# A change to a kernel

A Trainium2 kernel in Tile for eight cores. Each change is traced through the code before it is run; then its result is given, and at the end why.

## The inputs

From the reference program:

~~~python
kernel_name = 'mk_early_fusion_d1_tok_img1024_r4_79979d'
~~~

The reference program's inputs, by name, type and shape, before any split over the cores:

~~~text
x: bfloat16 [16, 3, 96, 96]
txt: bfloat16 [16, 77, 256]
L0_tok_W: bfloat16 [768, 256]
L0_tok_b: bfloat16 [256]
L0_tok_cls_token: bfloat16 [1, 1, 256]
L0_tok_pos_embedding: bfloat16 [1, 37, 256]
L0_tok_gamma: bfloat16 [256]
L0_tok_beta: bfloat16 [256]
L0_attn_W_dq: bfloat16 [128, 256]
L0_attn_W_uq: bfloat16 [256, 128]
L0_attn_W_dkv: bfloat16 [128, 256]
L0_attn_W_uk: bfloat16 [256, 128]
L0_attn_W_uv: bfloat16 [256, 128]
L0_attn_W_o: bfloat16 [256, 256]
L0_ffn_w_gate: bfloat16 [1024, 256]
L0_ffn_w_up: bfloat16 [1024, 256]
L0_ffn_w_down: bfloat16 [256, 1024]
~~~

## The kernel

This version passes the check below.

~~~python
from contextlib import ExitStack
import ml_dtypes
import numpy as np
import concourse.bass as bass
import concourse.tile as tile
from concourse import mybir
from concourse.libnrt import (
    PhysicalAddress,
    get_dma_mask_from_physical,
    logical_to_physical_core_id,
)
F32 = mybir.dt.float32
BF = mybir.dt.bfloat16
HF = mybir.dt.float16
ALU = mybir.AluOpType
ACT = mybir.ActivationFunctionType
AX = mybir.AxisListType
T = 114
E = 256
NH = 16
MAGIC = 1536.0
GROUPS = [list(range(8))]
CORE8 = ("core_a", "core_b", "hbm")
def input_shard_spec():
    return {
        "x": (CORE8, None, None, None),
        "txt": (CORE8, None, None),
        "L0_ffn_w_gate": (CORE8, None),
        "L0_ffn_w_up": (CORE8, None),
        "L0_ffn_w_down": (None, CORE8),
    }
NC_ = 128 + 5 * T
def _positions():
    p0 = np.arange(T)
    p1 = p0.copy()
    p1[:64] = np.arange(64) + 37
    p1[64:101] = np.arange(37)
    return p0, p1
def _consts():
    c = np.zeros((128, NC_), np.float32)
    c[:, :128] = np.eye(128)
    for b, pos in enumerate(_positions()):
        ok = pos[None, :] <= pos[:, None]
        m = np.where(ok, 0.0, -1e30)
        o = 128 + T + 2 * T * b
        c[:T, o : o + T] = m
        c[:T, o + T : o + 2 * T] = m.T
    o = 128
    for i in range(36):
        for r in (1 + i, 65 + i):
            c[i + 1, o + r] = 1
            c[37, o + r] = 1
    for r in (0, 64):
        c[0, o + r] = 1
        c[38, o + r] = 1
    return c.astype(ml_dtypes.bfloat16)
def kernel(tc, ins, outs):
    nc = tc.nc
    out = outs[0]
    W = ins["L0_tok_W"]
    cst_dram = nc.inline_tensor(_consts(), name="cst")
    ET = mybir.EngineType
    with (
        ExitStack() as stack,
        tc.sbuf_pool(name="sb", bufs=1) as sb,
        tc.psum_pool(name="pa", bufs=1) as pa,
    ):
        S = [pa.tile([128, 512], F32, name="S%d" % i) for i in range(4)]
        Q = [pa.tile([128, 512], F32, name="Q%d" % i) for i in range(2)]
        G = [pa.tile([128, 512], F32, name="G%d" % i) for i in range(2)]
        def st_(shape, dt, name):
            return sb.tile(shape, dt, name=name)
        def mm(out, lhsT, rhs, start=True, stop=True):
            nc.tensor.matmul(out, lhsT, rhs, start=start, stop=stop, skip_group_check=True)
        manual = stack.enter_context(ExitStack())
        manual.enter_context(tc.manual_schedule(engines={ET.PE, ET.Activation, ET.DVE, ET.Pool}))
        warm = st_([128, 512], BF, "warm")
        nc.vector.memset(warm[:], 0.0)
        xr = st_([72, 768], BF, "xr")
        nc.sync.dma_start(out=xr[:], in_=ins["x"].rearrange("b c (r p) w -> (b c r) (p w)", p=8))
        cst = st_([128, NC_], BF, "cst")
        nc.scalar.dma_start(out=cst[:, 0 : 128 + T], in_=cst_dram[:, 0 : 128 + T])
        wt = st_([128, 6, E], BF, "wt")
        Wv = W.rearrange("(n q) e -> q n e", q=128)
        nc.sync.dma_start(out=wt[:, 0:3, :], in_=Wv[:, 0:3, :])
        nc.sync.dma_start(out=wt[:, 3:6, :], in_=Wv[:, 3:6, :])
        pbc = st_([39, E], BF, "pbc")
        nc.scalar.dma_start(out=pbc[0:37, :], in_=ins["L0_tok_pos_embedding"][0, :, :])
        nc.gpsimd.dma_start(out=pbc[37:38, :], in_=ins["L0_tok_b"][:].unsqueeze(0))
        nc.gpsimd.dma_start(out=pbc[38:39, :], in_=ins["L0_tok_cls_token"][0, :, :])
        gam = st_([T, E], BF, "gam")
        nc.gpsimd.dma_start(out=gam[:], in_=ins["L0_tok_gamma"][:].partition_broadcast(T))
        tx = st_([T, 2, E], BF, "tx")
        beta = ins["L0_tok_beta"][:]
        txt = ins["txt"]
        fw = st_([128, 3, E], BF, "fw")
        nc.gpsimd.dma_start(out=tx[0:37, 0, :], in_=beta.partition_broadcast(37))
        nc.gpsimd.dma_start(out=fw[:, 0, :], in_=ins["L0_ffn_w_gate"][:, :])
        nc.gpsimd.dma_start(out=tx[64:101, 1, :], in_=beta.partition_broadcast(37))
        nc.gpsimd.dma_start(out=fw[:, 1, :], in_=ins["L0_ffn_w_up"][:, :])
        nc.gpsimd.dma_start(
            out=fw[:, 2, :].rearrange("p (a i) -> p a i", a=2),
            in_=ins["L0_ffn_w_down"].rearrange("(a p) i -> p a i", p=128),
        )
        wuq = st_([128, 2, 128], BF, "wuq")
        nc.sync.dma_start(out=wuq[:], in_=ins["L0_attn_W_uq"].rearrange("(a p) l -> p a l", p=128))
        wdq = st_([128, E], BF, "wdq")
        nc.sync.dma_start(out=wdq[:], in_=ins["L0_attn_W_dq"][:, :])
        nc.scalar.dma_start(out=tx[37:T, 0, :], in_=txt[0, :, :])
        nc.scalar.dma_start(out=tx[0:64, 1, :], in_=txt[1, 0:64, :])
        nc.sync.dma_start(out=tx[101:T, 1, :], in_=txt[1, 64:77, :])
        wuk = st_([128, 2, 128], BF, "wuk")
        nc.sync.dma_start(out=wuk[:], in_=ins["L0_attn_W_uk"].rearrange("(a p) l -> p a l", p=128))
        wdkv = st_([128, E], BF, "wdkv")
        nc.sync.dma_start(out=wdkv[:], in_=ins["L0_attn_W_dkv"][:, :])
        wo = st_([128, 2, E], BF, "wo")
        nc.sync.dma_start(out=wo[:], in_=ins["L0_attn_W_o"].rearrange("(a p) j -> p a j", p=128))
        nc.sync.dma_start(out=cst[:, 128 + T :], in_=cst_dram[:, 128 + T :])
        wuv = st_([128, 2, 128], BF, "wuv")
        nc.gpsimd.dma_start(out=wuv[:], in_=ins["L0_attn_W_uv"].rearrange("(a p) l -> p a l", p=128))
        nc.scalar.preload_act_table_set("natural_log_exp_and_others")
        ident = cst[:, 0:128]
        sel = cst[0:39, 128 : 128 + T]
        o = 128 + T
        maskq = [cst[0:T, o + 2 * T * b : o + 2 * T * b + T] for b in range(2)]
        maskt = [cst[0:T, o + 2 * T * b + T : o + 2 * T * b + 2 * T] for b in range(2)]
        eps = st_([128, 1], F32, "eps")
        nc.vector.memset(eps[:], 1e-5)
        neghalf = st_([128, 1], F32, "neghalf")
        nc.vector.memset(neghalf[:], -0.5)
        onesf = st_([128, 128], F32, "onesf")
        nc.vector.memset(onesf[:], 1.0)
        mq = st_([128, 2, NH, 32], HF, "mq")
        mk = st_([128, 2, NH, 32], HF, "mk")
        xT = st_([128, 12, 37], BF, "xT")
        nc.vector.memset(xT[:, :, 0:1], 0.0)
        nc.vector.memset(mq[:], 0.0)
        nc.vector.memset(mk[:], 0.0)
        negm = [st_([T, NH, 32], BF, "negm%d" % b) for b in range(2)]
        va = [st_([T, NH, 17], HF, "va%d" % b) for b in range(2)]
        for b in range(2):
            nc.vector.memset(negm[b][:], 0.0)
            nc.vector.memset(va[b][:, :, 16:17], 1.0)
        tall = st_([128, 8, 3], F32, "tall")
        wall = [st_([128, 8, E], BF, "wall%d" % t) for t in range(3)]
        oall = [st_([T, 8, n], BF, "oall%d" % i) for i, n in enumerate((E, E))]
        for t in oall:
            nc.gpsimd.memset(t[:], 0.0)
        cc = stack.enter_context(
            tc.collective(replica_groups=GROUPS, shared_outs=[t[:] for t in (tall, *wall, *oall)], sems=6)
        )
        fill = Q[0]
        def fillers(n, cols=512):
            for _ in range(n):
                mm(fill[:, 0:cols], warm[:, 0:128], warm[:, 0:cols])
        def fillers2(n, bank):
            for _ in range(n):
                mm(bank[:], warm[:, 0:128], warm[:])
        fillers(5)
        xr2 = st_([72, 6, 8, 16], BF, "xr2")
        nc.vector.tensor_copy(out=xr2[:], in_=xr[:].rearrange("q (p v s) -> q v p s", p=8, v=6))
        for v in range(6):
            mm(
                S[v // 3][:, 72 * (v % 3) : 72 * (v % 3) + 72], xr2[:, v].rearrange("q p s -> q (p s)"),
                ident[0:72, 0:72].rearrange("p (r h) -> p h r", h=2),
            )
        fillers(1)
        for k in range(2):
            nc.vector.tensor_copy(
                out=xT[:, :, 1:].rearrange("p q (r v) -> p q r v", v=6)[:, :, :, 3 * k : 3 * k + 3],
                in_=S[k][:, 0:216].rearrange("p (v q r) -> p q r v", v=3, r=6),
            )
        mm(S[2][0:T, 0:E], sel, pbc[:], True, False)
        for n in range(6):
            c, hf = n // 2, n % 2
            for b in range(2):
                mm(
                    S[2][64 * b : 64 * b + 37, 0:E], xT[:, 6 * hf + 3 * b + c, :],
                    wt[:, n, :], False, n == 5,
                )
        bsel = st_([T, 2], F32, "bsel")
        for b in range(2):
            nc.vector.tensor_reduce(
                out=bsel[:, b : b + 1], in_=ident[0:T, 64 * b : 64 * b + 37], axis=AX.X, op=ALU.add
            )
        nc.vector.tensor_scalar(
            out=bsel[:], in0=bsel[:], scalar1=1e4, scalar2=1e4, op0=ALU.mult, op1=ALU.subtract
        )
        kone = st_([128, 1], F32, "kone")
        nc.vector.tensor_reduce(
            out=kone[:], in_=ident.rearrange("p (i r) -> p i r", r=32)[:, :, 16:17], axis=AX.XY, op=ALU.add
        )
        identh = st_([128, 128], HF, "identh")
        nc.vector.tensor_copy(out=identh[:], in_=ident)
        part = st_([128, 3], F32, "part")
        def absum(i):
            nc.vector.tensor_reduce(
                out=part[:, i : i + 1], in_=fw[:, i, :], axis=AX.X, op=ALU.add, apply_absolute_value=True
            )
        absum(0)
        wuqT = st_([128, E], BF, "wuqT")
        pu_ = G[0]
        for a in range(2):
            mm(pu_[:, 128 * a : 128 * a + 128], wuq[:, a, :], ident)
        nc.scalar.copy(out=wuqT[:], in_=pu_[:, 0:E])
        fillers(1)
        pB = G[1]
        mqT = st_([128, 2, E], HF, "mqT")
        for jb in range(2):
            mm(pB[:, 256 * jb : 256 * jb + 256], wuqT[:, 128 * jb : 128 * jb + 128], wdq[:])
        pA = G[0]
        for cb in range(2):
            mm(pA[:, 256 * cb : 256 * cb + 256], wdq[:, 128 * cb : 128 * cb + 128], wuqT[:])
        wT = st_([128, 3, E], BF, "wT")
        pfw = Q[1]
        def fw_t(i):
            for a in range(2):
                mm(
                    pfw[:, 256 * (i % 2) + 128 * a : 256 * (i % 2) + 128 * a + 128],
                    fw[:, i, 128 * a : 128 * a + 128], ident,
                )
        fillers(1)
        fw_t(0)
        fw_t(1)
        fillers(1)
        h = st_([T, 2, E], F32, "h")
        st0 = st_([T, 6], F32, "st0")
        nc.vector.bn_stats(out=st0[:], in_=S[2][0:T, 0:E])
        mv0 = st_([T, 2], F32, "mv0")
        nc.vector.bn_aggr(out=mv0[:], in_=st0[:])
        t0 = st_([T, E], F32, "t0")
        nc.vector.scalar_tensor_tensor(
            out=t0[:], in0=S[2][0:T, 0:E], scalar=mv0[:, 0:1], in1=gam[:], op0=ALU.subtract, op1=ALU.mult
        )
        rb = st_([T, 2], F32, "rb")
        ln0 = st_([T, 1], F32, "ln0")
        nc.scalar.activation(out=ln0[:], in_=mv0[:, 1:2], func=ACT.Ln, bias=eps[0:T, :])
        def rstd0(b):
            nc.scalar.activation(
                out=rb[:, b : b + 1], in_=ln0[:], func=ACT.Exp, scale=-0.5, bias=bsel[:, b : b + 1]
            )
        rstd0(0)
        nc.scalar.copy(out=mqT[:].rearrange("p k e -> p (k e)"), in_=pB[:])
        rstd0(1)
        x1 = [st_([T, E], HF, "x1%d" % b) for b in range(2)]
        m1 = [st_([T, 2], F32, "m1%d" % b) for b in range(2)]
        s1 = [st_([T, 6], F32, "s1%d" % b) for b in range(2)]
        r1, ln1 = [None, None], [None, None]
        x1T = [st_([128, 2, T], HF, "x1T%d" % b) for b in range(2)]
        def blend(b):
            nc.vector.scalar_tensor_tensor(
                out=h[:, b, :], in0=t0[:], scalar=rb[:, b : b + 1], in1=tx[:, b, :], op0=ALU.mult, op1=ALU.add
            )
        def stats(b):
            nc.vector.bn_stats(out=s1[b][:], in_=h[:, b, :])
            nc.vector.bn_aggr(out=m1[b][:], in_=s1[b][:])
        def rstd1(b):
            ln1[b] = st_([T, 1], F32, "ln1%d" % b)
            r1[b] = st_([T, 1], F32, "r1%d" % b)
            nc.scalar.activation(out=ln1[b][:], in_=m1[b][:, 1:2], func=ACT.Ln, bias=eps[0:T, :])
        def rstd1_exp(b):
            nc.scalar.activation(out=r1[b][:], in_=ln1[b][:], func=ACT.Exp, scale=-0.5)
        def normed(b):
            nc.vector.tensor_scalar(
                out=x1[b][:], in0=h[:, b, :], scalar1=m1[b][:, 0:1], scalar2=r1[b][:], op0=ALU.subtract, op1=ALU.mult
            )
        def x1t(b):
            px = (S[0], G[1])[b]
            for a in range(2):
                mm(px[:, a * T : a * T + T], x1[b][:, 128 * a : 128 * a + 128], identh[0:T, 0:T])
            return px
        def x1_evac(b, px):
            eng = (nc.vector.tensor_copy, nc.scalar.copy)[b]
            eng(out=x1T[b][:].rearrange("p a t -> p (a t)"), in_=px[:, 0 : 2 * T])
        woT = st_([128, 2, E], BF, "woT")
        keffT = st_([128, E], HF, "keffT")
        for kc in range(2):
            for a in range(2):
                mm(
                    S[0][:, 256 * kc + 128 * a : 256 * kc + 128 * a + 128],
                    wo[:, a, 128 * kc : 128 * kc + 128], ident,
                )
        for jb in range(2):
            mm(S[3][:, 0:E], wuk[:, jb, :], mqT[:, jb, :], jb == 0, jb == 1)
        nc.scalar.copy(out=woT[:].rearrange("p k e -> p (k e)"), in_=S[0][:])
        blend(0)
        stats(0)
        rstd1(0)
        rstd1_exp(0)
        nc.scalar.copy(out=keffT[:], in_=S[3][:, 0:E])
        nc.scalar.mul(out=mq[:, :, :, 0:16], in_=pA[:].rearrange("p (k h d) -> p k h d", k=2, d=16), mul=0.25)
        absum(1)
        absum(2)
        def mask(i, m):
            mask_bank(S[i], m)
        def mask_bank(bank, m):
            mm(bank[0:T, 0 : 4 * T], ident[0:T, 0:T], m.unsqueeze(1).to_broadcast([T, 4, T]), True, False)
        mask(1, maskq[0])
        veff = st_([128, E], HF, "veff")
        mv = st_([128, 2, E], HF, "mv")
        for jb in range(2):
            mm(Q[0][:, 0:E], wuv[:, jb, :], woT[:, jb, :], jb == 0, jb == 1)
        normed(0)
        px0 = x1t(0)
        nc.scalar.copy(out=veff[:], in_=Q[0][:, 0:E])
        pD = G[1]
        for cb in range(2):
            mm(pD[:, 256 * cb : 256 * cb + 256], wdkv[:, 128 * cb : 128 * cb + 128], keffT[:])
        mm(S[3][:, 0:3], onesf[:], part[:])
        nc.scalar.copy(out=mk[:, :, :, 0:16], in_=pD[:].rearrange("p (k h d) -> p k h d", k=2, d=16))
        tot = st_([128, 3], F32, "tot")
        nc.scalar.copy(out=tot[:], in_=S[3][:, 0:3])
        inc = cc.remote_dma_broadcast_einops(tall[:], tot[:], remote_sem=cc.sems[0], repeat="R p f -> S p R f")
        cc.wait_inc(cc.sems[0], inc, acquire=[tall[:]])
        for cb in range(2):
            mm(S[2][:, 256 * cb : 256 * cb + 256], wdkv[:, 128 * cb : 128 * cb + 128], veff[:])
        blend(1)
        x1_evac(0, px0)
        qT = [st_([128, 4 * T], HF, "qT%d" % b) for b in range(2)]
        q2 = [st_([128, 4 * T], HF, "q2%d" % b) for b in range(2)]
        kT = [st_([128, 4 * T], HF, "kT%d" % b) for b in range(2)]
        pq, pk = Q, G
        def project(b, m, p):
            for c in range(4):
                for kc in range(2):
                    mm(
                        p[:, c * T : c * T + T], m[:, kc, 4 * c : 4 * c + 4, :].rearrange("p h d -> p (h d)"),
                        x1T[b][:, kc, :], c == 0 and kc == 0, kc == 1,
                    )
        def q_evac(b):
            nc.scalar.copy(out=qT[b][:], in_=pq[b][:, 0 : 4 * T])
        def k_evac(b):
            o, i = kT[b][:], pk[b][:, 0 : 4 * T]
            if b == 0:
                nc.vector.tensor_scalar(out=o, in0=i, scalar1=kone[:], scalar2=None, op0=ALU.add)
            else:
                nc.scalar.activation(out=o, in_=i, func=ACT.Identity, bias=kone[:])
        pv = (G[0], Q[0])
        def vv(b):
            for kc in range(2):
                mm(pv[b][0:T, 0:E], x1T[b][:, kc, :], mv[:, kc, :], kc == 0, kc == 1)
        def va_evac(b):
            nc.scalar.copy(
                out=va[b][:, :, 0:16], in_=pv[b][0:T, 0:E].rearrange("p (h d) -> p h d", d=16)
            )
        def scores(banks, lhs, rhs):
            for c in range(4):
                ct = slice(c * T, c * T + T)
                for i, bank in banks:
                    r = slice(32 * i, 32 * i + 32)
                    mm(bank[0:T, ct], lhs[r, ct], rhs[r, ct], False, c == 3)
        def row_max(b, i, bank):
            nc.vector.tensor_reduce(
                out=negm[b][:].rearrange("p (c i) r -> p c i r", i=4)[:, :, i, 16],
                in_=bank[0:T, 0 : 4 * T].rearrange("p (c k) -> p c k", c=4),
                axis=AX.X, op=ALU.max, negate=True,
            )
        def sub_max(b):
            for c in range(4):
                mm(
                    pq[b][:, c * T : c * T + T], negm[b][:, 4 * c : 4 * c + 4, :].rearrange("p h r -> p (h r)"),
                    ident[0:T, 0:T], False, True,
                )
            (nc.scalar.copy, nc.vector.tensor_copy)[b](out=q2[b][:], in_=pq[b][:, 0 : 4 * T])
        ex = [st_([T, 4, 4 * T], BF, "ex%d" % b) for b in range(2)]
        py = (G[0], Q[1])
        def expo(b, i, bank):
            nc.scalar.activation(out=ex[b][:, i, :], in_=bank[0:T, 0 : 4 * T], func=ACT.Exp)
        def pvmm(b, ii):
            for i in ii:
                for c in range(4):
                    hh = 4 * c + i
                    mm(py[b][0:T, 17 * hh : 17 * hh + 17], ex[b][:, i, c * T : c * T + T], va[b][:, hh, :])
        def weight_stats():
            nc.gpsimd.tensor_tensor(out=ws4[:], in0=tall[:, 0:4, :], in1=tall[:, 4:8, :], op=ALU.add)
            nc.gpsimd.tensor_tensor(out=ws2[:], in0=ws4[:, 0:2, :], in1=ws4[:, 2:4, :], op=ALU.add)
            nc.gpsimd.tensor_tensor(out=wmean[:], in0=ws2[:, 0, :], in1=ws2[:, 1, :], op=ALU.add)
            nc.gpsimd.tensor_scalar(
                out=wmean[:], in0=wmean[:], scalar1=1.0 / (1024 * 256), scalar2=1e-5, op0=ALU.mult, op1=ALU.max
            )
            for k in range(2):
                nc.gpsimd.tensor_scalar(
                    out=thr[:, k, :], in0=wmean[:], scalar1=0.5 - k, scalar2=1.0, op0=ALU.mult, op1=ALU.mult
                )
        ws4 = st_([128, 4, 3], F32, "ws4")
        ws2 = st_([128, 2, 3], F32, "ws2")
        wmean = st_([128, 3], F32, "wmean")
        thr = st_([128, 2, 3], F32, "thr")
        sgn = st_([128, 2, 3, E], BF, "sgn")
        tern = [st_([128, E], BF, "tern%d" % t) for t in range(3)]
        def ternary(eng, i):
            for k in range(2):
                eng.tensor_scalar(
                    out=sgn[:, k, i, :], in0=wT[:, i, :], scalar1=thr[:, k, i : i + 1], scalar2=None,
                    op0=(ALU.is_gt, ALU.is_lt)[k],
                )
            eng.tensor_tensor(out=tern[i][:], in0=sgn[:, 0, i, :], in1=sgn[:, 1, i, :], op=ALU.subtract)
        def share(i):
            inc = cc.remote_dma_broadcast_einops(
                wall[i][:], tern[i][:], remote_sem=cc.sems[1 + i], repeat="R p f -> S p R f"
            )
            cc.wait_inc(cc.sems[1 + i], inc, acquire=[wall[i][:]])
        project(0, mq, pq[0])
        project(0, mk, pk[0])
        stats(1)
        rstd1(1)
        nc.vector.tensor_copy(out=wT[:, 0:2, :], in_=pfw[:].rearrange("p (i e) -> p i e", i=2))
        rstd1_exp(1)
        nc.scalar.copy(out=mv[:].rearrange("p k e -> p (k e)"), in_=S[2][:])
        q_evac(0)
        normed(1)
        mask(3, maskq[0])
        mask(0, maskq[0])
        px1 = x1t(1)
        x1_evac(1, px1)
        k_evac(0)
        mask(2, maskq[0])
        weight_stats()
        for a in range(2):
            mm(Q[1][:, 128 * a : 128 * a + 128], fw[:, 2, 128 * a : 128 * a + 128], ident)
        nc.scalar.copy(out=wT[:, 2, :], in_=Q[1][:, 0:E])
        for i in range(3):
            ternary(nc.gpsimd, i)
            share(i)
        scores([(i, S[i]) for i in range(4)], qT[0], kT[0])
        project(1, mk, pk[1])
        k_evac(1)
        project(1, mq, pq[1])
        q_evac(1)
        for i in range(4):
            row_max(0, i, S[i])
        vv(0)
        va_evac(0)
        first = (S[0], S[1], G[1], S[2])
        for bank in first:
            mask_bank(bank, maskq[1])
        scores(list(enumerate(first)), qT[1], kT[1])
        sub_max(0)
        for i in range(4):
            row_max(1, i, first[i])
        second = (S[3], G[0], S[0], S[1])
        for bank in second[:3]:
            mask_bank(bank, maskt[0])
        vv(1)
        va_evac(1)
        mask_bank(second[3], maskt[0])
        scores(list(enumerate(second)), kT[0], q2[0])
        for i in range(4):
            expo(0, i, second[i])
        third = (Q[0], G[1], S[2], S[3])
        mask_bank(Q[0], maskt[1])
        mask_bank(G[1], maskt[1])
        sub_max(1)
        mask_bank(S[2], maskt[1])
        mask_bank(S[3], maskt[1])
        pvmm(0, (0, 1))
        scores(list(enumerate(third)), kT[1], q2[1])
        for i in range(4):
            expo(1, i, third[i])
        pvmm(0, (2, 3))
        fillers2(2, S[1])
        pvmm(1, (0, 1))
        fillers2(1, S[1])
        pvmm(1, (2,))
        fillers2(1, S[1])
        pvmm(1, (3,))
        h1 = [st_([T, E], F32, "h1%d" % b) for b in range(2)]
        obuf = st_([T, 2, E], BF, "obuf")
        xqT = [st_([128, 2, T], BF, "xqT%d" % b) for b in range(2)]
        sg = [st_([T, 3], F32, "sg%d" % b) for b in range(2)]
        sl = [st_([T, 2, 512], F32, "sl%d" % b) for b in range(2)]
        z = [st_([T, 1024], F32, "z%d" % b) for b in range(2)]
        zq = [st_([T, 2, 512], HF, "zq%d" % b) for b in range(2)]
        zT = [st_([128, 8, T], BF, "zT%d" % b) for b in range(2)]
        def small(n, name):
            return st_([T, n], F32, name)
        xqs = [None, None]
        dsq = st_([T, E], BF, "dsq")
        pyv, rs, hs, m2, r2, d, am, qs, qr, sx, ama, rc, qz, sz, sd, pzs = ([None, None] for _ in range(16))
        def alloc(b):
            n = "%d" % b
            pyv[b] = py[b][0:T, 0 : 17 * NH].rearrange("p (h d) -> p h d", d=17)
            rs[b] = small(NH, "rs" + n)
            hs[b], m2[b] = small(1, "hs" + n), small(1, "m2" + n)
            for one, w, nm in (
                (r2, 1, "r2"), (am, 1, "am"), (qs, 1, "qs"), (qr, 1, "qr"), (sx, 1, "sx"), (ama, 1, "ama"),
                (rc, 1, "rc"), (qz, 1, "qz"), (sz, 1, "sz"), (sd, 1, "sd"), (d, E, "d"),
            ):
                one[b] = small(w, nm + n)
            xqs[b] = st_([T, E], HF, "xq" + n)
        def head_sum(b):
            nc.vector.reciprocal(out=rs[b][:], in_=pyv[b][:, :, 16])
        def head_norm(b):
            nc.vector.tensor_tensor(
                out=h1[b][:].rearrange("p (h d) -> p h d", d=16), in0=pyv[b][:, :, 0:16],
                in1=rs[b][:].unsqueeze(2).to_broadcast([T, NH, 16]), op=ALU.mult,
            )
        def resid2(b):
            nc.vector.tensor_tensor_reduce(
                out=h1[b][:], in0=h1[b][:], in1=h[:, b, :], scale=1.0, scalar=0.0,
                op0=ALU.add, op1=ALU.add, accum_out=hs[b][:],
            )
        def center2(b):
            nc.vector.tensor_scalar(
                out=d[b][:], in0=h1[b][:], scalar1=256.0, scalar2=hs[b][:], op0=ALU.mult, op1=ALU.subtract
            )
        def var2(b):
            nc.scalar.activation(
                out=dsq[:], in_=d[b][:], func=ACT.Square, scale=1.0 / 4096, accum_out=m2[b][:]
            )
        def rstd2(b):
            nc.gpsimd.tensor_scalar(
                out=r2[b][:], in0=m2[b][:], scalar1=1e-5, scalar2=65536e-10, op0=ALU.add, op1=ALU.mult
            )
            nc.gpsimd.tensor_tensor(out=r2[b][:], in0=r2[b][:], in1=neghalf[0:T], op=ALU.pow)
        def amax2(b):
            nc.vector.tensor_reduce(out=am[b][:], in_=d[b][:], axis=AX.X, op=ALU.max, apply_absolute_value=True)
        def qscale2(b):
            nc.vector.reciprocal(out=qs[b][:], in_=am[b][:])
            nc.vector.tensor_scalar(
                out=qr[b][:], in0=qs[b][:], scalar1=1.0 / (256e-5 * 1e-5 ** 0.5), scalar2=127.0,
                op0=ALU.min, op1=ALU.mult,
            )
        def quant2(b):
            nc.vector.tensor_scalar(
                out=xqs[b][:], in0=d[b][:], scalar1=qr[b][:], scalar2=MAGIC, op0=ALU.mult, op1=ALU.add
            )
        def dequant2(b):
            nc.gpsimd.tensor_scalar(
                out=sx[b][:], in0=am[b][:], scalar1=r2[b][:], scalar2=1.0, op0=ALU.mult, op1=ALU.max
            )
            nc.gpsimd.tensor_scalar(
                out=sg[b][:], in0=wmean[0:T, :], scalar1=sx[b][:], scalar2=1e-5 / 127.0, op0=ALU.mult, op1=ALU.mult
            )
        pxq = [None, None]
        def xq_t(b):
            pxq[b] = G[b]
            for a in range(2):
                mm(pxq[b][:, a * T : a * T + T], xqs[b][:, 128 * a : 128 * a + 128], identh[0:T, 0:T])
        def xq_evac(b):
            nc.scalar.activation(
                out=xqT[b][:].rearrange("p a t -> p (a t)"), in_=pxq[b][:, 0 : 2 * T], func=ACT.Copy, bias=-MAGIC
            )
        def ffn_in(b, hf, t):
            for kc in range(2):
                mm(
                    S[2 * hf + t][0:T, :], xqT[b][:, kc, :],
                    wall[t][:, 4 * hf : 4 * hf + 4, 128 * kc : 128 * kc + 128], kc == 0, kc == 1,
                )
        def silu(b, hf):
            nc.scalar.activation(
                out=sl[b][:, hf, :], in_=S[2 * hf][0:T, :], func=ACT.Silu, scale=sg[b][:, 0:1]
            )
        def zmul(b, hf):
            nc.vector.scalar_tensor_tensor(
                out=z[b][:, 512 * hf : 512 * hf + 512], in0=S[2 * hf + 1][0:T, :], scalar=sg[b][:, 1:2], in1=sl[b][:, hf, :],
                op0=ALU.mult, op1=ALU.mult,
            )
        def zmax(b):
            nc.vector.tensor_reduce(
                out=ama[b][:], in_=z[b][:], axis=AX.X, op=ALU.max, apply_absolute_value=True
            )
        def zscale(b):
            nc.vector.reciprocal(out=rc[b][:], in_=ama[b][:])
            nc.vector.tensor_scalar(
                out=qz[b][:], in0=rc[b][:], scalar1=1e5, scalar2=127.0, op0=ALU.min, op1=ALU.mult
            )
            nc.gpsimd.tensor_scalar(
                out=sz[b][:], in0=ama[b][:], scalar1=1e-5, scalar2=1.0 / 127.0, op0=ALU.max, op1=ALU.mult
            )
            nc.gpsimd.tensor_tensor(out=sd[b][:], in0=sz[b][:], in1=wmean[0:T, 2:3], op=ALU.mult)
        def zquant(b):
            zv, zo = z[b], zq[b][:].rearrange("p h f -> p (h f)")
            cuts = ((0, 512, 1024), (640, 1024))[b]
            if b == 1:
                nc.vector.tensor_scalar(
                    out=zo[:, 0:640], in0=zv[:, 0:640], scalar1=qz[b][:], scalar2=MAGIC, op0=ALU.mult, op1=ALU.add
                )
            for lo, hi in zip(cuts, cuts[1:]):
                nc.scalar.activation(
                    out=zo[:, lo:hi], in_=zv[:, lo:hi], func=ACT.Copy, scale=qz[b][:], bias=MAGIC
                )
        def zq_t(b):
            pzs[b] = Q
            for hf in range(2):
                for a in range(4):
                    mm(pzs[b][hf][:, a * T : a * T + T], zq[b][:, hf, 128 * a : 128 * a + 128], identh[0:T, 0:T])
        def z_evac(b, hf):
            o = zT[b][:, 4 * hf : 4 * hf + 4, :].rearrange("p a t -> p (a t)")
            i = pzs[b][hf][:, 0 : 4 * T]
            if b == 1 and hf == 1:
                nc.vector.tensor_scalar(out=o, in0=i, scalar1=-MAGIC, scalar2=None, op0=ALU.add)
            else:
                nc.scalar.activation(out=o, in_=i, func=ACT.Copy, bias=-MAGIC)
        pd = [None, None]
        def down(b, cols=slice(0, E)):
            pd[b] = G[b if cols.start == 0 else 0]
            n = cols.stop - cols.start
            for a in range(8):
                mm(pd[b][0:T, 0:n], zT[b][:, a, :], wall[2][:, a, cols], a == 0, a == 7)
        def result(b, cols):
            nc.vector.scalar_tensor_tensor(
                out=obuf[:, b, cols], in0=pd[b][0:T, 0 : cols.stop - cols.start], scalar=sd[b][:],
                in1=h1[b][:, cols], op0=ALU.mult, op1=ALU.add,
            )
        def store(b):
            oo = out.rearrange("(r b) t e -> b t r e", b=2)[b]
            if b == 0:
                nc.sync.dma_start(out=oo, in_=oall[b][:])
            else:
                nc.sync.dma_start(out=oo[37:101], in_=oall[b][0:64])
                nc.scalar.dma_start(out=oo[0:37], in_=oall[b][64:101])
                nc.sync.dma_start(out=oo[101:T], in_=oall[b][101:T])
        alloc(0)
        alloc(1)
        head_sum(0)
        head_norm(0)
        resid2(0)
        center2(0)
        var2(0)
        nc.scalar.preload_act_table(ACT.Silu)
        rstd2(0)
        amax2(0)
        qscale2(0)
        head_sum(1)
        dequant2(0)
        quant2(0)
        fillers2(4, Q[0])
        xq_t(0)
        head_norm(1)
        fillers2(2, Q[0])
        xq_evac(0)
        ffn_in(0, 0, 0)
        resid2(1)
        center2(1)
        var2(1)
        rstd2(1)
        amax2(1)
        qscale2(1)
        dequant2(1)
        quant2(1)
        silu(0, 0)
        ffn_in(0, 1, 0)
        silu(0, 1)
        ffn_in(0, 0, 1)
        xq_t(1)
        xq_evac(1)
        ffn_in(0, 1, 1)
        zmul(0, 0)
        zmul(0, 1)
        zmax(0)
        ffn_in(1, 0, 0)
        silu(1, 0)
        ffn_in(1, 0, 1)
        ffn_in(1, 1, 0)
        silu(1, 1)
        ffn_in(1, 1, 1)
        zscale(0)
        zmul(1, 0)
        zquant(0)
        zmul(1, 1)
        fillers2(3, G[1])
        zq_t(0)
        z_evac(0, 0)
        z_evac(0, 1)
        zmax(1)
        down(0)
        zscale(1)
        zquant(1)
        result(0, slice(0, E))
        fillers2(2, G[1])
        zq_t(1)
        z_evac(1, 0)
        z_evac(1, 1)
        halves = [slice(0, 128), slice(128, 256)]
        for cols in halves:
            down(1, cols)
            result(1, cols)
        for arm in tc.SwitchCoreId([ET.Pool], n=256):
            rank, node = arm.logical % 8, arm.node_id_4
            root = logical_to_physical_core_id(arm.logical - rank, node, trn_type="TRN2")
            to = PhysicalAddress.from_phys(root, node_id=node)
            near = [
                logical_to_physical_core_id(arm.logical - rank + r, node, trn_type="TRN2") for r in range(8)
            ]
            masks = [get_dma_mask_from_physical(p, root) for p in near]
            arrivals = sum(bin(m).count("1") for m in masks)
            whole = slice(0, E)
            for b, parts in ((0, [whole]), (1, halves)):
                for cols in parts:
                    cc.remote_dma(
                        oall[b][:, rank, cols], obuf[:, b, cols], remote_sem=cc.sems[4 + b],
                        pid=to.pnc, routing_id=to.rid, dma_engine_mask=masks[rank],
                    )
                if rank == 0:
                    cc.wait_inc(cc.sems[4 + b], len(parts) * arrivals, acquire=[oall[b][:]])
        store(0)
        store(1)
~~~

## The check

Each version is built for the chip and then run in the instruction-level simulator with its race detector on. The run must end, and the outputs must be finite and agree with the reference within bounds. A version can fail by a data race, a semaphore race, a deadlock, NaN or inf, wrong values, a read of memory that it has not written, or a refusal by the build. The simulator fills memory that was never written with NaN and refuses most reads of bytes that still belong to an earlier tile. Tile gives a tile its slot at its first write; tiles of one tag take their slots in the order in which the code first writes them, while other ready work may be reordered; a deadlock over slots is found when the kernel is built.

## Change 1, to the kernel above

~~~diff
--- before.py
+++ after.py
@@ -147,7 +147,7 @@
         for t in oall:
             nc.gpsimd.memset(t[:], 0.0)
         cc = stack.enter_context(
-            tc.collective(replica_groups=GROUPS, shared_outs=[t[:] for t in (tall, *wall, *oall)], sems=6)
+            tc.collective(replica_groups=GROUPS, shared_outs=[t[:] for t in (tall, *wall, *oall)], sems=7)
         )
         fill = Q[0]
         def fillers(n, cols=512):
@@ -672,7 +672,7 @@
         zq_t(1)
         z_evac(1, 0)
         z_evac(1, 1)
-        halves = [slice(0, 128), slice(128, 256)]
+        halves = [slice(0, 144), slice(144, 256)]
         for cols in halves:
             down(1, cols)
             result(1, cols)
@@ -686,7 +686,7 @@
             masks = [get_dma_mask_from_physical(p, root) for p in near]
             arrivals = sum(bin(m).count("1") for m in masks)
             whole = slice(0, E)
-            for b, parts in ((0, [whole]), (1, halves)):
+            for b, parts in ((0, [whole]), (1, halves[:1])):
                 for cols in parts:
                     cc.remote_dma(
                         oall[b][:, rank, cols], obuf[:, b, cols], remote_sem=cc.sems[4 + b],
@@ -694,5 +694,10 @@
                     )
                 if rank == 0:
                     cc.wait_inc(cc.sems[4 + b], len(parts) * arrivals, acquire=[oall[b][:]])
+        last = halves[1]
+        inc = cc.remote_dma_broadcast_einops(
+            oall[1][:, :, last], obuf[:, 1, last], remote_sem=cc.sems[6], repeat="R p f -> S p R f"
+        )
+        cc.wait_inc(cc.sems[6], inc, acquire=[oall[1][:]])
         store(0)
         store(1)
~~~

### Trace

1. The diff, hunk by hunk.
 - `sems=6` becomes `sems=7`, so index 6 exists in `cc.sems`.
 - `halves` moves the cut from column 128 to 144. This touches `down(1, cols)`, `result(1, cols)`, G[1], G[0], `wall[2]`, `obuf[:, 1, cols]` and `h1[1]`.
 - The arm loop sends only `halves[:1]` for b=1, on `cc.sems[5]`.
 - A new broadcast sends `obuf[:, 1, 144:256]` into `oall[1][:, :, 144:256]` on `cc.sems[6]`, followed by a wait that acquires `oall[1]`.

2. Semaphore indices. `tall` uses 0, `share(i)` uses 1, 2 and 3, the arms use 4 and 5, and the new send uses 6. With seven entries the last index is 6, so it is in range. No other line increments or waits on index 6, so no other stream's increment can meet its wait.

3. Shapes of the down projection. First trip: `cols.start == 0` gives `pd[1] = G[1]` and n = 144. Eight matmuls run over a = 0..7, start at a=0 and stop at a=7, writing `G[1][0:114, 0:144]` (576 bytes of a 2 KiB bank). Second trip: start = 144 selects G[0] and n = 112, or 448 bytes. `wall[2][:, a, 144:256]` is 112 wide and matches. Does the selector depend on 128? It tests only for zero, so no.

4. Are the banks free? G[0] last held `down(0)`, read by `result(0, slice(0, E))`, which precedes the loop; Tile tracks that read before the new write. G[1] held `fillers2(2, G[1])`, and the first matmul of the group has start set. The Trainium skill's PSUM page says such a matmul clears the bits over the bank and overwrites. The two halves use different banks, so neither clears the other's partial sums.

5. Coverage of `obuf`. `result(1, ...)` writes columns 0:144 from `pd[1][0:T, 0:144]`, then 144:256 from `pd[1][0:T, 0:112]`. The arm reads `obuf[:, 1, 0:144]` and the broadcast reads `obuf[:, 1, 144:256]`. Together they cover 256 columns, every one written first.

6. Count on `cc.sems[5]`. Each of eight ranks sends once, with `dma_engine_mask=masks[rank]`. `arrivals` is the sum of the mask bits over the eight, and the wait takes `len(parts) * arrivals` with `len(parts)` = 1. One send per rank matches one unit. For b=0 it is likewise 1. The old factor 2 fell with the send it counted.

7. The broadcast's pattern. Earlier calls have destination [128, 8, 3] with source [128, 3], and [128, 8, 256] with [128, 256], under `R p f -> S p R f`. Here the destination is [114, 8, 112] and the source [114, 112]: p = 114, R = 8, f = 112. Axes agree. Each run is 224 bytes and rows step by 256 elements. Does the helper accept 114 partitions and a sliced free dimension? Its body is not printed. `remote_dma` already moves 114 partitions of column slices of the same tiles, so the transfer is not foreign to the hardware path; the helper itself remains unseen.

8. Does a peer's last-part write race with root's `wait_inc(cc.sems[5], ..., acquire=[oall[1][:]])`? The acquire covers all 256 columns while peers may still be landing 144:256. But the printed read of `oall[1]` is only in `store(1)`, which comes after `cc.wait_inc(cc.sems[6], inc, acquire=[oall[1][:]])`. The first acquire is a wait, and apart from the broadcast itself no load or store of those bytes is printed between the two waits. The two remote parts occupy disjoint columns.

9. Root's final read needs both parts. Root's Pool stream passes sems[5] in the arm, then sems[6]; `store(1)` depends on the last acquire, so 0:144 and 144:256 are both in. On ranks 1 to 7, columns 144:256 receive real data and 0:144 keep the memset zeros. `store(1)` there waits on sems[6], so incoming writes precede its read. The memset of `oall` precedes the collective's opening, and `oall` is in `shared_outs`.

10. Can the waits circle? Root holds its own broadcast behind sems[5]. The peers' first sends sit before their sems[6] waits and need nothing from root's last broadcast. All eight first parts arrive, root proceeds, and all eight broadcasts arrive. The call stands outside the `SwitchCoreId` arms, so every core issues it once.

11. Space: no tile is added or grown.

12. Weighing. Counts, columns, banks and order agree. The riskiest access is the remote write into `oall[1][:, :, last]` against the whole-tile acquire and the stores; the wait on `cc.sems[6]` before `store(1)` closes it. What remains is a refusal inside the unseen broadcast helper for 114 partitions or a strided slice. The forecast is a pass.

Verdict before the run: it passes the check (chance of passing: 70 in 100).

### Result

The version passed the check.

## Why change 1 passed

A near version failed with a semaphore race:

~~~text
concourse.bass_interp.WorkerRaceCondition: Worker process crashed during simulation: 1 (exit code 1)
[cut]
~~~

From that version to this one:

~~~diff
--- before.py
+++ after.py
@@ -148,5 +148,5 @@
             nc.gpsimd.memset(t[:], 0.0)
         cc = stack.enter_context(
-            tc.collective(replica_groups=GROUPS, shared_outs=[t[:] for t in (tall, *wall, *oall)], sems=6)
+            tc.collective(replica_groups=GROUPS, shared_outs=[t[:] for t in (tall, *wall, *oall)], sems=7)
         )
         fill = Q[0]
@@ -697,7 +697,7 @@
         last = halves[1]
         inc = cc.remote_dma_broadcast_einops(
-            oall[1][:, :, last], obuf[:, 1, last], remote_sem=cc.sems[5], repeat="R p f -> S p R f"
+            oall[1][:, :, last], obuf[:, 1, last], remote_sem=cc.sems[6], repeat="R p f -> S p R f"
         )
-        cc.wait_inc(cc.sems[5], inc, acquire=[oall[1][:]])
+        cc.wait_inc(cc.sems[6], inc, acquire=[oall[1][:]])
         store(0)
         store(1)
~~~

The likeliest place to break was the semaphore of the new broadcast. Each rank sends columns 0:144 to root on `cc.sems[5]`, and root announces `len(parts) * arrivals` there, now with one part. The last columns come by a separate push that raises a semaphore on every core, and nothing orders a peer's push against another peer's first part. `remote_sem=cc.sems[6]`, matched by `cc.wait_inc(cc.sems[6], inc, acquire=[oall[1][:]])` and made possible by `sems=7`, keeps the counts apart.

As called here, `cc.wait_inc` only declares a count and the buffer that it acquires. `store(1)` reads `oall[1]`, so on root it waits for both.

The near version differs only in `sems=6` and in putting the broadcast and its wait on `cc.sems[5]`. There a peer's broadcast increment could help fill the count meant for first parts. Ranks 1 to 7 announce nothing on that slot in their arms, so the join pads them up to root's total while remote increments may be landing. The run is classed as a semaphore race, but the printed message names only a race condition in a worker. The printed message lists worker 1, which is core 0, the root, and the padding is on ranks 1 to 7 only, so the first of these two pairs is the one reported. The deciding rule, a separate semaphore for a stream that is waited for separately and whose increments are ordered neither after the other stream's wait nor after the increments which that wait counts, rests on the code and the tool facts; the skill's DMA page warns alike about two DMAs in flight sharing a semaphore.

On a chip. No chip run of this version is shown, and a pass in the simulator leaves that open.

The trace in hindsight. Step 2 decided it: no other printed line uses index 6.

Steps 8 and 9 misread the wait. Step 8, "The first acquire is a wait", is false: `wait_inc` as called here executes nothing itself and makes later uses of `oall[1]` wait. Step 9, "Root's Pool stream passes sems[5] in the arm", is false: Pool is not held in the arm; `store(1)` needs both counts. Step 10, "Root holds its own broadcast behind sems[5]", stands: the broadcast writes `oall[1]`, which that `wait_inc` acquires, and the peers' first sends need nothing from root's broadcast, so no cycle can form there.

Step 7 rested on the unprinted helper; the run settles that it accepts the [114, 8, 112] slice. Recounted: 144·4 = 576, 112·4 = 448, 112·2 = 224 bytes.

To carry over. When part of a gather to one core is moved to a broadcast and the two are waited for separately, check that the broadcast has its own semaphore, unless its increments are ordered after the old stream's wait or after the increments which that wait counts, and that the old stream's announced count drops by exactly the sends removed.
